# A change to a kernel

A Trainium2 kernel in Tile for eight cores. Each change is traced through the code before it is run; then its result is given, and at the end why.

## The inputs

From the reference program:

~~~python
kernel_name = 'mk_audio_tower_d1_tok_audfeat768_r4_4eade9'
~~~

The reference program's inputs, by name, type and shape, before any split over the cores:

~~~text
x: bfloat16 [128, 125, 192]
L0_tok_gamma: bfloat16 [192]
L0_tok_beta: bfloat16 [192]
L0_tok_w: bfloat16 [192]
L0_tok_b: bfloat16 [1]
L0_attn_w_qkv: bfloat16 [192, 2304]
L0_attn_w_out: bfloat16 [768, 192]
L0_attn_b_out: bfloat16 [192]
L0_ffn_shared_gate: bfloat16 [192, 384]
L0_ffn_shared_up: bfloat16 [192, 384]
L0_ffn_shared_down: bfloat16 [384, 192]
L0_ffn_routed_gate: bfloat16 [3, 192, 384]
L0_ffn_routed_up: bfloat16 [3, 192, 384]
L0_ffn_routed_down: bfloat16 [3, 384, 192]
L0_ffn_router_w: bfloat16 [192, 3]
L0_ffn_routing_bias: bfloat16 [3]
~~~

## The kernel

This version passes the check below.

~~~python
import numpy as np
import ml_dtypes
from contextlib import ExitStack
import concourse.bass as bass
import concourse.tile as tile
from concourse import mybir
BF = mybir.dt.bfloat16
F32 = mybir.dt.float32
ACT = mybir.ActivationFunctionType
ALU = mybir.AluOpType
AX = mybir.AxisListType
ET = mybir.EngineType
NB, NT, KP, D = 16, 125, 87, 192
H, DH, E, I = 12, 64, 3, 384
HP = H // 2
INNER = H * DH
GB = 4
NG = NB // GB
GT = GB * KP
CH = 116
NCH = GT // CH
EPS = 1e-5
NBLK = HP * GB
UB = 5
NU = (NBLK + UB - 1) // UB
TAB_A = "natural_log_exp_and_others"
TAB_B = "silu_and_others"
def input_shard_spec():
    return {"x": (("core_a", "core_b", "hbm"), None, None)}
def kernel(tc, ins, outs):
    nc = tc.nc
    out = outs[0]
    x = ins["x"]
    ident_np = np.eye(128, dtype=np.float32).astype(ml_dtypes.bfloat16)
    iota_np = np.broadcast_to(np.arange(KP, dtype=np.float32), (128, KP)).astype(ml_dtypes.bfloat16)
    cb_np = np.concatenate([ident_np, iota_np], axis=1)
    tri_np = np.where(np.arange(NT)[None, :] < np.arange(128)[:, None], -1e-30, 0.0).astype(np.float32)
    cb_d = nc.inline_tensor(np.ascontiguousarray(cb_np), name="cbf")
    tri_d = nc.inline_tensor(tri_np, name="ctri")
    with ExitStack() as es:
        cp = es.enter_context(tc.sbuf_pool(name="const", bufs=1))
        wk = es.enter_context(tc.sbuf_pool(name="work", bufs=2))
        pp = es.enter_context(tc.psum_pool(name="ps", bufs=4))
        es.enter_context(tc.manual_schedule(engines={ET.PE, ET.Activation}))
        TT = nc.vector.tensor_tensor
        STT = nc.vector.scalar_tensor_tensor
        TS = nc.vector.tensor_scalar
        MM = nc.tensor.matmul
        def ps(dtype=F32):
            return pp.tile([128, 2, 512 if dtype == F32 else 1024], dtype, name="ps2", tag="ps2")
        dma = nc.sync.dma_start
        cb = cp.tile([128, 128 + KP], BF, name="cb")
        tri = cp.tile([128, NT], F32, name="tri")
        x_sb = cp.tile([128, NB, D], BF, name="x_sb")
        gb = cp.tile([128, 3, D], BF, name="gb")
        b0 = cp.tile([128, 1], BF, name="b0")
        xv = x[:, :, :].rearrange("b n d -> n b d")
        def load_x(g):
            dma(out=x_sb[:NT, g * GB:(g + 1) * GB, :], in_=xv[:, g * GB:(g + 1) * GB, :])
        load_x(0)
        dma(out=gb[:, 0, :], in_=ins["L0_tok_gamma"][:].partition_broadcast(128))
        dma(out=gb[:, 1, :], in_=ins["L0_tok_w"][:].partition_broadcast(128))
        dma(out=cb[:, :], in_=cb_d[:, :])
        dma(out=tri[:, :], in_=tri_d[:, :])
        dma(out=gb[:, 2, :], in_=ins["L0_tok_beta"][:].partition_broadcast(128))
        dma(out=b0[:, :], in_=ins["L0_tok_b"][:].partition_broadcast(128))
        wqkv = cp.tile([128, 2, 3 * INNER], BF, name="wqkv")
        dma(out=wqkv[:, 0, :], in_=ins["L0_attn_w_qkv"][0:128, :])
        dma(out=wqkv[64:128, 1, :], in_=ins["L0_attn_w_qkv"][128:192, :])
        load_x(1)
        load_x(2)
        load_x(3)
        ident = cb[:, 0:128]
        iota = cb[:, 128:128 + KP]
        dma(out=x_sb[NT:NT + 1, :, :], in_=ins["L0_attn_b_out"][:].partition_broadcast(NB).unsqueeze(0))
        wout = cp.tile([128, HP, D], BF, name="wout")
        dma(out=wout[:, :, :], in_=ins["L0_attn_w_out"][:, :].rearrange("(a p) d -> p a d", p=128))
        rw = cp.tile([128, 3, E], BF, name="rw")
        rwd = ins["L0_ffn_router_w"]
        dma(out=rw[:, 0, :], in_=rwd[0:128, :])
        dma(out=rw[0:64, 1, :], in_=rwd[128:192, :])
        dma(out=rw[64:128, 1, :], in_=rwd[0:64, :])
        dma(out=rw[:, 2, :], in_=rwd[64:192, :])
        rb = cp.tile([128, E], BF, name="rb")
        dma(out=rb[:, :], in_=ins["L0_ffn_routing_bias"][:].partition_broadcast(128))
        wgu = cp.tile([128, 2, 2, 4, I], BF, name="wgu")
        for j, nm in enumerate(("gate", "up")):
            s = ins["L0_ffn_shared_" + nm]
            r = ins["L0_ffn_routed_" + nm]
            dma(out=wgu[:, 0, j, 0, :], in_=s[0:128, :])
            dma(out=wgu[0:64, 1, j, 0, :], in_=s[128:192, :])
            dma(out=wgu[:, 0, j, 1:4, :], in_=r[:, 0:128, :].rearrange("e k i -> k e i"))
            dma(out=wgu[0:64, 1, j, 1:4, :], in_=r[:, 128:192, :].rearrange("e k i -> k e i"))
        wd = cp.tile([128, 4, 3, D], BF, name="wd")
        dma(out=wd[:, 0, :, :], in_=ins["L0_ffn_shared_down"][:, :].rearrange("(a p) d -> p a d", p=128))
        dma(out=wd[:, 1:4, :, :].rearrange("p e a d -> p (e a) d"),
            in_=ins["L0_ffn_routed_down"][:, :, :].rearrange("e (a p) d -> p (e a) d", p=128))
        ones = cp.tile([128, 64], BF, name="ones")
        epst = cp.tile([128, 1], F32, name="epst")
        P = cp.tile([128, NB, 2 * CH + KP], BF, name="P")
        nc.gpsimd.memset(P[96:128, 0:GB, CH:CH + KP], 1.0)
        nc.gpsimd.memset(wqkv[0:64, 1, :].bitcast(F32), 0.0)
        nc.gpsimd.memset(ones[:, :], 1.0)
        nc.gpsimd.memset(epst[:, :], EPS)
        nc.gpsimd.memset(P[96:128, GB:, CH:CH + KP], 1.0)
        nc.gpsimd.memset(P[:, :, 0:CH], 0.0)
        nc.gpsimd.memset(P[:, :, CH + KP:], 0.0)
        nc.gpsimd.memset(wgu[64:128, 1, :, :, :].bitcast(F32), 0.0)
        nc.scalar.preload_act_table_set(TAB_A)
        gw = cp.tile([128, D], F32, name="gw")
        junk = cp.tile([128, D], F32, name="junk")
        gsum = cp.tile([128, 1], F32, name="gsum")
        bsum = cp.tile([128, 1], F32, name="bsum")
        csum = cp.tile([128, 1], F32, name="csum")
        STT(out=gw[:], in0=gb[:, 0, :], scalar=1.0, in1=gb[:, 1, :], op0=ALU.mult, op1=ALU.mult, accum_out=gsum[:])
        xn = cp.tile([128, NB, D], BF, name="xn")
        rank = cp.tile([128, NB], F32, name="rank")
        sc = cp.tile([128, NB], F32, name="sc")
        rstd = cp.tile([128, NB], F32, name="rstd")
        nmr = cp.tile([128, NB], F32, name="nmr")
        G = [dict() for _ in range(NG)]
        def moments(t, st, n):
            me, mo, ce, co = st[:n, :, 1], st[:n, :, 4], st[:n, :, 2], st[:n, :, 5]
            TT(out=t[:n, 0], in0=me, in1=mo, op=ALU.add)
            TT(out=t[:n, 1], in0=me, in1=mo, op=ALU.subtract)
            TT(out=t[:n, 2], in0=ce, in1=co, op=ALU.add)
            TT(out=t[:n, 1], in0=t[:n, 1], in1=t[:n, 1], op=ALU.mult)
            STT(out=t[:n, 3], in0=t[:n, 1], scalar=D / 4.0, in1=t[:n, 2], op0=ALU.mult, op1=ALU.add)
        def sel_a(g):
            bs = range(g * GB, (g + 1) * GB)
            gs = slice(g * GB, (g + 1) * GB)
            n = NT
            dot = wk.tile([128, GB], F32, name="dot")
            st = wk.tile([128, GB, 6], F32, name="st")
            for i, b in enumerate(bs):
                nc.vector.bn_stats(out=st[:n, i, :], in_=x_sb[:n, b, :])
            t = wk.tile([128, 10, GB], F32, name="tsm")
            moments(t, st, n)
            TS(out=t[:n, 4], in0=t[:n, 3], scalar1=1.0 / D, scalar2=EPS, op0=ALU.mult, op1=ALU.add)
            nc.scalar.activation(out=t[:n, 5], in_=t[:n, 4], func=ACT.Ln)
            nc.scalar.activation(out=t[:n, 6], in_=t[:n, 5], func=ACT.Exp, scale=-0.5)
            for i, b in enumerate(bs):
                STT(out=junk[:n], in0=x_sb[:n, b, :], scalar=1.0, in1=gw[:n], op0=ALU.mult, op1=ALU.mult,
                    accum_out=dot[:n, i:i + 1])
            if g == 0:
                STT(out=junk[:], in0=gb[:, 2, :], scalar=1.0, in1=gb[:, 1, :], op0=ALU.mult, op1=ALU.mult,
                    accum_out=bsum[:])
                TT(out=csum[:], in0=bsum[:], in1=b0[:], op=ALU.add)
            TT(out=t[:n, 7], in0=t[:n, 6], in1=t[:n, 6], op=ALU.mult)
            TT(out=t[:n, 7], in0=t[:n, 7], in1=t[:n, 4], op=ALU.mult)
            TS(out=t[:n, 7], in0=t[:n, 7], scalar1=-0.5, scalar2=1.5, op0=ALU.mult, op1=ALU.add)
            TT(out=rstd[:n, gs], in0=t[:n, 6], in1=t[:n, 7], op=ALU.mult)
            STT(out=nmr[:n, gs], in0=t[:n, 0], scalar=-0.5, in1=rstd[:n, gs], op0=ALU.mult, op1=ALU.mult)
            TT(out=t[:n, 8], in0=dot[:n, :], in1=rstd[:n, gs], op=ALU.mult)
            STT(out=t[:n, 9], in0=nmr[:n, gs], scalar=gsum[:n, 0:1], in1=t[:n, 8], op0=ALU.mult, op1=ALU.add)
            TS(out=sc[:n, gs], in0=t[:n, 9], scalar1=csum[:n, 0:1], scalar2=None, op0=ALU.add)
            s3 = wk.tile([128, 3, GB], BF, name="s3")
            nc.vector.tensor_copy(out=s3[:n, 0], in_=sc[:n, gs])
            TT(out=t[:n, 0], in0=sc[:n, gs], in1=s3[:n, 0], op=ALU.subtract)
            nc.vector.tensor_copy(out=s3[:n, 1], in_=t[:n, 0])
            TT(out=s3[:n, 2], in0=t[:n, 0], in1=s3[:n, 1], op=ALU.subtract)
            G[g]["s3"] = s3
            if g > 0:
                for i, b in enumerate(bs):
                    nc.gpsimd.tensor_scalar(out=xn[:n, b, :], in0=x_sb[:n, b, :], scalar1=rstd[:n, b:b + 1],
                                            scalar2=nmr[:n, b:b + 1], op0=ALU.mult, op1=ALU.add)
        def sel_b(g):
            bs = range(g * GB, (g + 1) * GB)
            n = NT
            s3 = G[g]["s3"]
            srow = ps()
            for i, b in enumerate(bs):
                for k in range(3):
                    MM(srow[:n, 0, i * n:(i + 1) * n], lhsT=s3[:n, k, i:i + 1].to_broadcast([n, n]),
                       rhs=ident[:n, :n], start=(k == 0), stop=(k == 2))
            if g == 0:
                for i, b in enumerate(bs):
                    nc.scalar.activation(out=xn[:n, b, :], in_=x_sb[:n, b, :], func=ACT.Identity,
                                         scale=rstd[:n, b:b + 1], bias=nmr[:n, b:b + 1])
            jk = wk.tile([128, NT], BF, name="jk")
            for i, b in enumerate(bs):
                STT(out=jk[:n], in0=srow[:n, 0, i * n:(i + 1) * n], scalar=sc[:n, b:b + 1], in1=tri[:n],
                    op0=ALU.subtract, op1=ALU.is_gt, accum_out=rank[:n, b:b + 1])
                TS(out=P[:n, b, CH:CH + KP], in0=iota[:n], scalar1=rank[:n, b:b + 1], scalar2=None, op0=ALU.is_equal)
        def sel_c(g):
            n = NT
            gx = ps()
            for i in range(GB):
                b = g * GB + i
                sl = slice(i * KP, (i + 1) * KP)
                MM(gx[:, 0, sl], lhsT=xn[:n, b, 0:128], rhs=P[:n, b, CH:CH + KP], start=True, stop=True)
                MM(gx[:, 1, sl], lhsT=xn[:n, b, 64:192], rhs=P[:n, b, CH:CH + KP], start=True, stop=True)
            G[g]["xnT"] = xnT = wk.tile([128, 2, GT], BF, name="xnT")
            nc.scalar.copy(out=xnT[:], in_=gx[:, :, 0:GT])
        def alloc_qkv(g):
            G[g]["qT"] = wk.tile([128, HP, GT], BF, name="qT")
            G[g]["kT"] = wk.tile([128, HP, GT], BF, name="kT")
            G[g]["V"] = wk.tile([128, GB, INNER], BF, name="V")
            G[g]["oT"] = wk.tile([128, HP, GT], BF, name="oT")
        def qk_unit(g, p):
            xnT = G[g]["xnT"]
            t = ps()
            for j in range(2):
                e0 = j * INNER + p * 128
                for k in range(2):
                    MM(t[:, j, 0:GT], lhsT=wqkv[:, k, e0:e0 + 128], rhs=xnT[:, k, :], start=(k == 0), stop=(k == 1))
            nc.scalar.copy(out=G[g]["qT"][:, p, :], in_=t[:, 0, 0:GT])
            nc.vector.tensor_copy(out=G[g]["kT"][:, p, :], in_=t[:, 1, 0:GT])
        def v_unit(g, b):
            xnT = G[g]["xnT"]
            bs = slice(b * KP, (b + 1) * KP)
            t = ps()
            for j in range(2):
                e0 = 2 * INNER + j * 384
                for k in range(2):
                    MM(t[:KP, j, 0:384], lhsT=xnT[:, k, bs], rhs=wqkv[:, k, e0:e0 + 384], start=(k == 0), stop=(k == 1))
            nc.scalar.copy(out=G[g]["V"][:KP, b, :].rearrange("p (a e) -> p a e", a=2), in_=t[:KP, :, 0:384])
        def qkv_units(g):
            alloc_qkv(g)
            return [lambda p=p: qk_unit(g, p) for p in range(HP)] + [lambda b=b: v_unit(g, b) for b in range(GB)]
        def at_r(g, u):
            qT, kT = G[g]["qT"], G[g]["kT"]
            blks = range(u * UB, min((u + 1) * UB, NBLK))
            nb = len(blks)
            T = ps()
            for i, blk in enumerate(blks):
                p, b = divmod(blk, GB)
                bs = slice(b * KP, (b + 1) * KP)
                for par in range(2):
                    r = slice(par * 64, par * 64 + 64)
                    MM(T[:KP, par, i * KP:(i + 1) * KP], lhsT=kT[r, p, bs], rhs=qT[r, p, bs], start=True, stop=True)
            at = wk.tile([128, 2, UB * KP], BF, name="at", bufs=3)
            nc.scalar.activation(out=at[:KP, :, 0:nb * KP], in_=T[:KP, :, 0:nb * KP], func=ACT.Exp, scale=DH ** -0.5)
            G[g]["at", u] = at
        def at_c(g, u):
            V, oT, at = G[g]["V"], G[g]["oT"], G[g]["at", u]
            blks = range(u * UB, min((u + 1) * UB, NBLK))
            w = len(blks) * KP
            O = ps()
            for i, blk in enumerate(blks):
                p, b = divmod(blk, GB)
                for par in range(2):
                    h = 2 * p + par
                    MM(O[par * 64:par * 64 + 64, 0, i * KP:(i + 1) * KP], lhsT=V[:KP, b, h * 64:(h + 1) * 64],
                       rhs=at[:KP, par, i * KP:(i + 1) * KP], start=True, stop=True)
            for par in range(2):
                MM(O[par * 64:par * 64 + 64, 1, 0:w], lhsT=ones[:KP, :], rhs=at[:KP, par, 0:w], start=True, stop=True)
            lz = wk.tile([128, UB * KP], F32, name="lz")
            rz = wk.tile([128, UB * KP], F32, name="rz")
            nc.scalar.activation(out=lz[:, 0:w], in_=O[:, 1, 0:w], func=ACT.Ln)
            nc.scalar.activation(out=rz[:, 0:w], in_=lz[:, 0:w], func=ACT.Exp, scale=-1.0)
            o0 = u * UB * KP
            TT(out=oT[:].rearrange("p a n -> p (a n)")[:, o0:o0 + w], in0=O[:, 0, 0:w], in1=rz[:, 0:w], op=ALU.mult)
        def attn_units(g):
            units = [lambda: (at_r(g, 0), at_r(g, 1))]
            for u in range(NU):
                def f(u=u):
                    at_c(g, u)
                    if u + 2 < NU:
                        at_r(g, u + 2)
                units.append(f)
            return units
        def wout_units(g):
            hp = ps()
            h = wk.tile([128, NCH, D], F32, name="h")
            st = wk.tile([128, NCH, 6], F32, name="st2")
            G[g]["h"], G[g]["st2"] = h, st
            n = CH
            def unit(c):
                hs = hp[:n, c // 2, (c % 2) * D:(c % 2 + 1) * D]
                t0 = g * GT + c * CH
                bl = list(range(t0 // KP, (t0 + CH - 1) // KP + 1))
                for i, b in enumerate(bl):
                    o = CH + t0 - b * KP
                    MM(hs, lhsT=P[:NT + 1, b, o:o + CH], rhs=x_sb[:NT + 1, b, :], start=(i == 0), stop=False)
                for p in range(HP):
                    MM(hs, lhsT=G[g]["oT"][:, p, c * CH:(c + 1) * CH], rhs=wout[:, p, :], start=False, stop=(p == HP - 1))
                nc.scalar.copy(out=h[:n, c, :], in_=hs)
                nc.vector.bn_stats(out=st[:n, c, :], in_=hs)
            return [lambda c=c: unit(c) for c in range(NCH)]
        def ln2(g):
            n = CH
            h, st = G[g]["h"], G[g]["st2"]
            t = wk.tile([128, 8, NCH], F32, name="tsm2")
            moments(t, st, n)
            nc.scalar.activation(out=t[:n, 4], in_=t[:n, 3], func=ACT.Ln, scale=1.0 / D, bias=epst[:n, 0:1])
            nc.scalar.activation(out=t[:n, 5], in_=t[:n, 4], func=ACT.Exp, scale=-0.5)
            STT(out=t[:n, 6], in0=t[:n, 0], scalar=-0.5, in1=t[:n, 5], op0=ALU.mult, op1=ALU.mult)
            hf = wk.tile([128, NCH, D], F32, name="hf", bufs=1)
            hn = wk.tile([128, NCH, 2 * D], BF, name="hn", bufs=1)
            G[g]["hn"] = hn
            for c in range(NCH):
                TS(out=hf[:n, c, :], in0=h[:n, c, :], scalar1=t[:n, 5, c:c + 1], scalar2=t[:n, 6, c:c + 1],
                   op0=ALU.mult, op1=ALU.add)
            nc.scalar.copy(out=hn[:n, :, 0:D], in_=hf[:n])
            TT(out=hn[:n, :, D:], in0=hf[:n], in1=hn[:n, :, 0:D], op=ALU.subtract)
        def tr(g):
            n = CH
            hn = G[g]["hn"]
            tp = ps(BF)
            for k in range(3):
                for c in range(NCH):
                    o = (k % 2) * GT + c * CH
                    nc.tensor.transpose(tp[:, k // 2, o:o + CH], in_=hn[:n, c, k * 128:(k + 1) * 128],
                                        identity=ident[:n, :n])
            G[g]["hnT"] = hnT = wk.tile([128, 3, GT], BF, name="hnT")
            nc.vector.tensor_copy(out=hnT[:, 0:2, :], in_=tp[:, 0, 0:2 * GT].rearrange("p (a t) -> p a t", a=2))
            nc.vector.tensor_copy(out=hnT[:, 2, :], in_=tp[:, 1, 0:GT])
        def router(g):
            n = CH
            hnT = G[g]["hnT"]
            lp = ps()
            for c in range(NCH):
                for k in range(3):
                    MM(lp[:n, 0, c * E:(c + 1) * E], lhsT=hnT[:, k, c * CH:(c + 1) * CH], rhs=rw[:, k, :],
                       start=(k == 0), stop=(k == 2))
            r = wk.tile([128, 4, NCH, E], F32, name="r")
            m = wk.tile([128, 2, NCH, 1], F32, name="m")
            TT(out=r[:n, 0], in0=lp[:n, 0, 0:NCH * E].rearrange("p (c e) -> p c e", c=NCH),
               in1=rb[:n].unsqueeze(1).to_broadcast([n, NCH, E]), op=ALU.add)
            nc.scalar.activation(out=r[:n, 1], in_=r[:n, 0], func=ACT.Exp, scale=-1.0)
            TS(out=r[:n, 1], in0=r[:n, 1], scalar1=1.0, scalar2=None, op0=ALU.add)
            nc.vector.reciprocal(out=r[:n, 0], in_=r[:n, 1])
            nc.vector.tensor_reduce(out=m[:n, 0], in_=r[:n, 0], axis=AX.X, op=ALU.min)
            TT(out=r[:n, 1], in0=r[:n, 0], in1=m[:n, 0].to_broadcast([n, NCH, E]), op=ALU.not_equal)
            TT(out=m[:n, 1], in0=r[:n, 1, :, 1:2], in1=r[:n, 1, :, 2:3], op=ALU.mult)
            kp = r[:n, 2]
            TS(out=kp[:, :, 0:1], in0=m[:n, 1], scalar1=-1.0, scalar2=1.0, op0=ALU.mult, op1=ALU.add)
            STT(out=kp[:, :, 1:2], in0=m[:n, 1], scalar=1.0, in1=r[:n, 1, :, 2:3], op0=ALU.add, op1=ALU.subtract)
            nc.vector.tensor_copy(out=kp[:, :, 2:3], in_=r[:n, 1, :, 2:3])
            TT(out=r[:n, 1], in0=kp, in1=r[:n, 0], op=ALU.mult)
            nc.vector.tensor_reduce(out=m[:n, 0], in_=r[:n, 1], axis=AX.X, op=ALU.add)
            nc.vector.reciprocal(out=m[:n, 1], in_=m[:n, 0])
            G[g]["cw"] = cw = wk.tile([128, NCH, E], F32, name="cw")
            TT(out=cw[:n], in0=r[:n, 1], in1=m[:n, 1].to_broadcast([n, NCH, E]), op=ALU.mult)
        def gu_units(g):
            G[g]["hT"] = hT = wk.tile([128, 4, 3, GT], BF, name="hT")
            hnT = G[g]["hnT"]
            def unit(e, it):
                gu = ps()
                for j in range(2):
                    for k in range(2):
                        MM(gu[:, j, 0:GT], lhsT=wgu[:, k, j, e, it * 128:(it + 1) * 128], rhs=hnT[:, k, :],
                           start=(k == 0), stop=(k == 1))
                sg = wk.tile([128, GT], BF, name="sg")
                nc.scalar.activation(out=sg[:], in_=gu[:, 0, 0:GT], func=ACT.Silu)
                TT(out=hT[:, e, it, :], in0=gu[:, 1, 0:GT], in1=sg[:], op=ALU.mult)
            return [lambda e=e, it=it: unit(e, it) for e in range(4) for it in range(3)]
        def dn_units(g):
            hT, h, cw = G[g]["hT"], G[g]["h"], G[g]["cw"]
            n = CH
            y = wk.tile([128, NCH, D], BF, name="y")
            def unit(c):
                dn = ps()
                for e in range(4):
                    for it in range(3):
                        MM(dn[:n, e // 2, (e % 2) * D:(e % 2 + 1) * D], lhsT=hT[:, e, it, c * CH:(c + 1) * CH],
                           rhs=wd[:, e, it, :], start=(it == 0), stop=(it == 2))
                a = wk.tile([128, D], F32, name="a")
                TT(out=a[:n], in0=dn[:n, 0, 0:D], in1=h[:n, c, :], op=ALU.add)
                for e in range(1, 4):
                    STT(out=(y[:n, c, :] if e == 3 else a[:n]), in0=dn[:n, e // 2, (e % 2) * D:(e % 2 + 1) * D],
                        scalar=cw[:n, c, e - 1:e], in1=a[:n], op0=ALU.mult, op1=ALU.add)
            return [lambda c=c: unit(c) for c in range(NCH)] + [lambda: send(g, y)]
        def send(g, y):
            ev = cp.tile([128, 8, NCH * D], BF, name=f"ev{g}")
            with tc.collective(replica_groups=[list(range(8))], shared_outs=[ev[:CH]], sems=1) as cc:
                (recv,) = cc.sems
                inc = cc.remote_dma_broadcast_einops(ev[:CH], y[:CH].rearrange("p c d -> p (c d)"), remote_sem=recv,
                                                     repeat="R p f -> S p R f")
                cc.wait_inc(recv, inc, acquire=[ev[:CH]])
            ov = out[:, :, :].rearrange("b k d -> (b k) d").rearrange("(r g c p) d -> g r p c d", r=8, g=NG, c=NCH)
            for r in range(8):
                dma(out=ov[g, r], in_=ev[:CH, r, :].rearrange("p (c d) -> p c d", c=NCH))
        def merge(a, b):
            na, nb = len(a), len(b)
            j = 0
            for i, f in enumerate(a):
                f()
                while j < nb and (j + 1) * na <= (i + 1) * nb:
                    b[j]()
                    j += 1
            for f in b[j:]:
                f()
        sel_a(0)
        sel_b(0)
        sel_c(0)
        sel_a(1)
        q0 = qkv_units(0)
        for f in q0[:8]:
            f()
        sel_b(1)
        for f in q0[8:]:
            f()
        sel_c(1)
        nxt = qkv_units(1)
        fill = nxt[:5]
        nxt = nxt[5:]
        for g in range(NG):
            merge(attn_units(g), fill)
            for f in wout_units(g):
                f()
            ln2(g)
            if g + 2 < NG:
                sel_a(g + 2)
            k = 6 if len(nxt) > 6 else len(nxt)
            for f in nxt[:k]:
                f()
            tr(g)
            if g + 2 < NG:
                sel_b(g + 2)
            router(g)
            nc.scalar.preload_act_table_set(TAB_B)
            merge(gu_units(g), nxt[k:])
            if g + 2 < NG:
                sel_c(g + 2)
            nc.scalar.preload_act_table_set(TAB_A)
            nxt = qkv_units(g + 2) if g + 2 < NG else []
            fill = dn_units(g)
        for f in fill:
            f()
~~~

## The check

Each version is built for the chip and then run in the instruction-level simulator with its race detector on. The run must end, and the outputs must be finite and agree with the reference within bounds. A version can fail by a data race, a semaphore race, a deadlock, NaN or inf, wrong values, a read of memory that it has not written, or a refusal by the build. The simulator fills memory that was never written with NaN and refuses most reads of bytes that still belong to an earlier tile. Tile gives a tile its slot at its first write; tiles of one tag take their slots in the order in which the code first writes them, while other ready work may be reordered; a deadlock over slots is found when the kernel is built.

## Change 1, to the kernel above

~~~diff
--- before.py
+++ after.py
@@ -25,6 +25,7 @@
 NU = (NBLK + UB - 1) // UB
 TAB_A = "natural_log_exp_and_others"
 TAB_B = "silu_and_others"
+LIM = 60.0
 def input_shard_spec():
     return {"x": (("core_a", "core_b", "hbm"), None, None)}
 def kernel(tc, ins, outs):
@@ -102,6 +103,8 @@
         nc.gpsimd.memset(wqkv[0:64, 1, :].bitcast(F32), 0.0)
         nc.gpsimd.memset(ones[:, :], 1.0)
         nc.gpsimd.memset(epst[:, :], EPS)
+        acc = cp.tile([128, UB * KP], F32, name="acc")
+        nc.gpsimd.memset(acc[:, :], 0.0)
         nc.gpsimd.memset(P[96:128, GB:, CH:CH + KP], 1.0)
         nc.gpsimd.memset(P[:, :, 0:CH], 0.0)
         nc.gpsimd.memset(P[:, :, CH + KP:], 0.0)
@@ -249,6 +252,9 @@
             rz = wk.tile([128, UB * KP], F32, name="rz")
             nc.scalar.activation(out=lz[:, 0:w], in_=O[:, 1, 0:w], func=ACT.Ln)
             nc.scalar.activation(out=rz[:, 0:w], in_=lz[:, 0:w], func=ACT.Exp, scale=-1.0)
+            lq = wk.tile([128, UB * KP], F32, name="lq")
+            nc.gpsimd.tensor_tensor(out=lq[:, 0:w], in0=lz[:, 0:w], in1=lz[:, 0:w], op=ALU.mult)
+            nc.gpsimd.tensor_tensor(out=acc[:, 0:w], in0=lq[:, 0:w], in1=acc[:, 0:w], op=ALU.add)
             o0 = u * UB * KP
             TT(out=oT[:].rearrange("p a n -> p (a n)")[:, o0:o0 + w], in0=O[:, 0, 0:w], in1=rz[:, 0:w], op=ALU.mult)
         def attn_units(g):
@@ -260,6 +266,45 @@
                         at_r(g, u + 2)
                 units.append(f)
             return units
+        def attn_max(g, b):
+            qT, kT, V, oT = (G[g][k] for k in ("qT", "kT", "V", "oT"))
+            bs = slice(b * KP, (b + 1) * KP)
+            w = 3 * KP
+            for hf in range(2):
+                S = ps()
+                for j in range(3):
+                    for par in range(2):
+                        r = slice(par * 64, par * 64 + 64)
+                        MM(S[:KP, par, j * KP:(j + 1) * KP], lhsT=qT[r, hf * 3 + j, bs], rhs=kT[r, hf * 3 + j, bs],
+                           start=True, stop=True)
+                nm = wk.tile([128, 2, 3], BF, name="nm", bufs=1)
+                nc.vector.tensor_reduce(out=nm[:KP], in_=S[:KP, :, 0:w].rearrange("p a (j m) -> p a j m", j=3),
+                                        axis=AX.X, op=ALU.max, negate=True)
+                T = ps()
+                for par in range(2):
+                    for j in range(3):
+                        MM(T[:KP, par, j * KP:(j + 1) * KP], lhsT=nm[:KP, par, j:j + 1].to_broadcast([KP, KP]),
+                           rhs=ident[:KP, :KP], start=(j == 0), stop=False, skip_group_check=True)
+                for j in range(3):
+                    for par in range(2):
+                        r = slice(par * 64, par * 64 + 64)
+                        MM(T[:KP, par, j * KP:(j + 1) * KP], lhsT=kT[r, hf * 3 + j, bs], rhs=qT[r, hf * 3 + j, bs],
+                           start=False, stop=True, skip_group_check=True)
+                at = wk.tile([128, 2, UB * KP], BF, name="at", bufs=3)
+                nc.scalar.activation(out=at[:KP, :, 0:w], in_=T[:KP, :, 0:w], func=ACT.Exp, scale=DH ** -0.5)
+                O = ps()
+                for j in range(3):
+                    for par in range(2):
+                        h = 2 * (hf * 3 + j) + par
+                        MM(O[par * 64:par * 64 + 64, 0, j * KP:(j + 1) * KP], lhsT=V[:KP, b, h * 64:(h + 1) * 64],
+                           rhs=at[:KP, par, j * KP:(j + 1) * KP], start=True, stop=True)
+                for par in range(2):
+                    MM(O[par * 64:par * 64 + 64, 1, 0:w], lhsT=ones[:KP, :], rhs=at[:KP, par, 0:w],
+                       start=True, stop=True)
+                rz = wk.tile([128, UB * KP], F32, name="rz")
+                nc.vector.reciprocal(out=rz[:, 0:w], in_=O[:, 1, 0:w])
+                TT(out=oT[:, hf * 3:hf * 3 + 3, bs], in0=O[:, 0, 0:w].rearrange("p (j n) -> p j n", j=3),
+                   in1=rz[:, 0:w].rearrange("p (j n) -> p j n", j=3), op=ALU.mult)
         def wout_units(g):
             hp = ps()
             h = wk.tile([128, NCH, D], F32, name="h")
@@ -346,10 +391,11 @@
                 nc.scalar.activation(out=sg[:], in_=gu[:, 0, 0:GT], func=ACT.Silu)
                 TT(out=hT[:, e, it, :], in0=gu[:, 1, 0:GT], in1=sg[:], op=ALU.mult)
             return [lambda e=e, it=it: unit(e, it) for e in range(4) for it in range(3)]
-        def dn_units(g):
+        def dn_units(g, last=False):
             hT, h, cw = G[g]["hT"], G[g]["h"], G[g]["cw"]
             n = CH
-            y = wk.tile([128, NCH, D], BF, name="y")
+            y = wk.tile([128, NCH * D + 2], BF, name="y")
+            yv = y[:, 0:NCH * D].rearrange("p (c d) -> p c d", c=NCH)
             def unit(c):
                 dn = ps()
                 for e in range(4):
@@ -359,19 +405,26 @@
                 a = wk.tile([128, D], F32, name="a")
                 TT(out=a[:n], in0=dn[:n, 0, 0:D], in1=h[:n, c, :], op=ALU.add)
                 for e in range(1, 4):
-                    STT(out=(y[:n, c, :] if e == 3 else a[:n]), in0=dn[:n, e // 2, (e % 2) * D:(e % 2 + 1) * D],
+                    STT(out=(yv[:n, c, :] if e == 3 else a[:n]), in0=dn[:n, e // 2, (e % 2) * D:(e % 2 + 1) * D],
                         scalar=cw[:n, c, e - 1:e], in1=a[:n], op0=ALU.mult, op1=ALU.add)
-            return [lambda c=c: unit(c) for c in range(NCH)] + [lambda: send(g, y)]
-        def send(g, y):
-            ev = cp.tile([128, 8, NCH * D], BF, name=f"ev{g}")
-            with tc.collective(replica_groups=[list(range(8))], shared_outs=[ev[:CH]], sems=1) as cc:
+            us = [lambda c=c: unit(c) for c in range(NCH)]
+            if last:
+                return [lambda: flag(y)] + us + [lambda: send(g, y, NCH * D + 2)]
+            return us + [lambda: send(g, y)]
+        def flag(y):
+            am = wk.tile([128, 1], F32, name="am", bufs=1)
+            nc.vector.tensor_reduce(out=am[:], in_=acc[:], axis=AX.X, op=ALU.max)
+            TS(out=y[:CH, NCH * D:], in0=am[:CH].to_broadcast([CH, 2]), scalar1=LIM * LIM, scalar2=0.0, op0=ALU.is_lt, op1=ALU.is_equal)
+        def send(g, y, w=NCH * D):
+            ev = G[g]["ev"]
+            with tc.collective(replica_groups=[list(range(8))], shared_outs=[ev[:CH, :, 0:w]], sems=1) as cc:
                 (recv,) = cc.sems
-                inc = cc.remote_dma_broadcast_einops(ev[:CH], y[:CH].rearrange("p c d -> p (c d)"), remote_sem=recv,
+                inc = cc.remote_dma_broadcast_einops(ev[:CH, :, 0:w], y[:CH, 0:w], remote_sem=recv,
                                                      repeat="R p f -> S p R f")
-                cc.wait_inc(recv, inc, acquire=[ev[:CH]])
+                cc.wait_inc(recv, inc, acquire=[ev[:CH, :, 0:w]])
             ov = out[:, :, :].rearrange("b k d -> (b k) d").rearrange("(r g c p) d -> g r p c d", r=8, g=NG, c=NCH)
             for r in range(8):
-                dma(out=ov[g, r], in_=ev[:CH, r, :].rearrange("p (c d) -> p c d", c=NCH))
+                dma(out=ov[g, r], in_=ev[:CH, r, 0:NCH * D].rearrange("p (c d) -> p c d", c=NCH))
         def merge(a, b):
             na, nb = len(a), len(b)
             j = 0
@@ -382,6 +435,8 @@
                     j += 1
             for f in b[j:]:
                 f()
+        for g in range(NG):
+            G[g]["ev"] = cp.tile([128, 8, NCH * D + 2], BF, name=f"ev{g}")
         sel_a(0)
         sel_b(0)
         sel_c(0)
@@ -416,6 +471,35 @@
                 sel_c(g + 2)
             nc.scalar.preload_act_table_set(TAB_A)
             nxt = qkv_units(g + 2) if g + 2 < NG else []
+            if g == NG - 1:
+                break
             fill = dn_units(g)
+        fill = dn_units(NG - 1, True)
         for f in fill:
             f()
+        bp = ps()
+        MM(bp[:1, 0, 0:8], lhsT=ones[:CH, 0:1], rhs=G[NG - 1]["ev"][:CH, :, NCH * D:NCH * D + 1].rearrange("p r o -> p (r o)"),
+           start=True, stop=True)
+        bad = cp.tile([1, 1], mybir.dt.int32, name="bad")
+        nbf = cp.tile([1, 1], F32, name="nbf")
+        nc.vector.tensor_reduce(out=nbf[:], in_=bp[:1, 0, 0:8], axis=AX.X, op=ALU.add)
+        nc.vector.tensor_copy(out=bad[:], in_=nbf[:])
+        nbad = nc.values_load(bad[:1, :1], min_val=0, max_val=8 * 128)
+        with tc.If(nbad > 0):
+            for g in range(NG):
+                sel_c(g)
+                for f in qkv_units(g):
+                    f()
+                for b in range(GB):
+                    attn_max(g, b)
+                for f in wout_units(g):
+                    f()
+                ln2(g)
+                tr(g)
+                router(g)
+                nc.scalar.preload_act_table_set(TAB_B)
+                for f in gu_units(g):
+                    f()
+                nc.scalar.preload_act_table_set(TAB_A)
+                for f in dn_units(g):
+                    f()
~~~

### Trace

1. The diff, hunk by hunk.
- `LIM = 60.0`: a constant.
- `acc`: const tile [128, 435] F32, zeroed on gpsimd.
- `at_c`: new tag `lq` (bufs 2) and two gpsimd operations over `lz` and `acc`.
- `attn_max`: new function; tag `nm` (bufs 1), three `ps2` tiles per half, `at`, `rz`, `oT`.
- `dn_units`: `y` becomes [128, 578], view `yv`, parameter `last`.
- `flag`: tag `am`, writes y[:116, 576:578].
- `send`: `ev` comes from G, with width `w`.
- `ev` tiles: made before `sel_a(0)`, now [128, 8, 578].
- Tail: break at g = 3, `dn_units(NG - 1, True)`, then `bp`, `nbf`, `bad`, `values_load`, and `tc.If` with a full recomputation.

2. `acc`. `nc.gpsimd.memset(acc[:, :], 0.0)` covers all 128 partitions and 435 columns. NBLK = 24, UB = 5, NU = 5. Units 0 to 3 have w = 435 and unit 4 has w = 348. Does each `lq` read find written `lz`? `lz[:, 0:w]` is written over all partitions from O[:, 1, 0:w]. That bank is filled by the two `ones` matmuls at partitions 0-63 and 64-127, so it is. `lq[:, 0:w]` is written before `acc` reads it. Both operations are SBUF to SBUF on gpsimd, which is legal, since no PSUM operand appears. The in-place `acc` keeps the same partitions, so each Q7 core reads only its own 16, and Tile also records the read-after-write.

3. Slots of `lz`. With 2 slots, the third `at_c` writes `lz` only after the gpsimd product of the first has read it. Can the gpsimd queue wait on something later on Activation? Its other loop work is the `xn` tensor_scalar of `sel_a(g + 2)`, traced after all attention units of g, and the sends. That `xn` needs rstd, hence the Ln/Exp on Activation, which come after the attention in fixed order. The products depend only on earlier `lz`. The send's `y` depends on dn matmuls and vector work traced before it. No cycle appears.

4. Space. Const, in bytes: cb 430, tri 500, x_sb 6144, gb 1152, wqkv 9216, wout 2304, wgu 12288, wd 4608, P 10208, gw and junk 1536, xn 6144, four ev at 9248 = 36992, acc 1740, small ones under 1 KiB; near 94 KB. Work, two slots: xnT 1392, qT/kT/oT 12528, V 6144, lz/rz/lq 5220, h 2304, hnT 2088, hT 8352, y 1156, sg 696, a 768, small ones near 750; about 83 KB. Then `at` 5220, hf and hn 4608. The total is near 187 KB, well under the usable 208 KiB.

5. Width of `y` and `ev`. For g = 0, 1, 2 w = 576: the source y[:116, 0:576] is fully written by three units through `yv`, and the destination is ev[:116, :, 0:576]. Columns 576:578 stay unwritten in ev0 to ev2. Does anything read them? The output DMA takes `ev[:CH, r, 0:NCH * D]`, and `bp` reads only G[3]["ev"]. For g = 3 w = 578, and `flag(y)` runs first in `fill`, so both extra columns are written before the send. The row pitch is 1156 bytes, a multiple of the element size.

6. `flag`. `am` is [128, 1], a max over `acc`, which is complete because attention of g = 3 was traced earlier. `am[:CH].to_broadcast([CH, 2])` matches the output [116, 2]. is_lt against 3600 gives 1 for a small value, and is_equal 0.0 turns it to 0. A NaN in `am` would give 0, then 1, and so count as bad. With Z near 87, ln Z is near 4.5, its square near 20, and 20 additions per column give near 400, below 3600. The expected flag is 0.

7. Tail matmul. lhsT is ones[:116, 0:1], so M = 1; rhs is [116, 8] with step 578. `cc.wait_inc(recv, inc, acquire=[ev[:CH, :, 0:w]])` orders the arrival before the read. The output bp[:1, 0, 0:8] lies in one bank with start=True. The vector reduce takes one PSUM input and writes F32; the copy to int32 is exact, since the sum is at most 8 × 116 = 928, within 1024. All cores receive the same eight flags, so they branch alike. `bad` is written before `values_load`.

8. Is the branch built soundly, even if skipped? `sel_c(g)` reads `xn` and `P`, const tiles never overwritten. `qkv_units(g)` makes fresh tiles. In `attn_max`, S uses banks par 0 and 1; each row half goes to its own bank. `tensor_reduce` with max takes [87, 2, 3, 87] to [87, 2, 3]; a max rounds once and does not accumulate, though its bf16 output could meet a builder check that is not printed.

9. T in `attn_max`. For par 0: j = 0 start=True, j = 1, 2 start=False, skip_group_check. The Trainium skill's PSUM page says first_mm clears bits across the whole bank over the written quadrants, so j = 1, 2 overwrite and the later kT/qT products accumulate. The columns are disjoint. The broadcast lhsT times ident gives -max of query n in column n, the softmax shift along queries. The K = 87 matmul and the later K = 64 one at partition 64 share bank 1; MATMULs start and complete in program order, as the TensorE page says, except for concurrency between different row tiles, and here the row ranges 0-86 and 64-127 overlap. For par 0 the ranges 0-86 and 0-63 overlap too.

10. Slots inside the branch. S, T, O take three of four `ps2` slots, each released by its reader (S by the reduce, T by the exp, O by reciprocal and TT). `nm` with one slot is freed by T's matmuls. `oT` is filled by 2 halves × 4 blocks, all 6 × 348 columns. `hp` is first written in unit 0 and no other `ps2` tile is taken before its third unit ends. No deadlock over slots.

11. Second sends. Each reuses `ev` of its group, which has output DMAs and, for g = 3, `bp` as earlier readers. The collective names it in shared_outs, and its readiness exchange should cover peers. Whether the builder accepts a collective inside `tc.If`, with manual order for PE and Activation, is not in the printed lines; nothing shows a refusal. Output WAW in DRAM is tracked.

12. Weighing. No fault was followed to a failure. What remains open is refusal by the build over the collective in the conditional or the bf16 max, and, more weakly, a hang there. The riskiest new access is the read of the flag columns of ev3 by the `bp` matmul; `cc.wait_inc(... acquire=[ev[:CH, :, 0:w]])` with w = 578, together with `flag(y)` first in the list, closes it. The forecast is a pass.

Verdict before the run: it passes the check (chance of passing: 69 in 100).

### Result

The version passed the check.

## Why change 1 passed

A near version read memory that it had not written, or went out of bounds:

~~~text
concourse.bass_interp.WorkerFailure: Worker process crashed during simulation: 1 (exit code 1), 2 (exit code 1), 3 (exit code 1), 4 (exit code 1), 5 (exit code 1), 6 (exit code 1), 7 (exit code 1), 8 (exit code 1)
Worker 1 raised RuntimeError: Attempt to read data for sbuf tensor y_2350 (id: 255) accessed memory that's partially uninitialized
(The other workers' errors are in this exception's `raised`, and on stderr.)
~~~

From that version to this one:

~~~diff
--- before.py
+++ after.py
@@ -415,5 +415,5 @@
             am = wk.tile([128, 1], F32, name="am", bufs=1)
             nc.vector.tensor_reduce(out=am[:], in_=acc[:], axis=AX.X, op=ALU.max)
-            TS(out=y[:CH, NCH * D:NCH * D + 1], in0=am[:CH], scalar1=LIM * LIM, scalar2=0.0, op0=ALU.is_lt, op1=ALU.is_equal)
+            TS(out=y[:CH, NCH * D:], in0=am[:CH].to_broadcast([CH, 2]), scalar1=LIM * LIM, scalar2=0.0, op0=ALU.is_lt, op1=ALU.is_equal)
         def send(g, y, w=NCH * D):
             ev = G[g]["ev"]
~~~

The easiest place to break is the last group's send. With `last` it calls `send(g, y, NCH * D + 2)`, so the broadcast source is `y[:CH, 0:w]` with w = 578, on 116 partitions.

The three units write columns 0 to 575 through `yv`. Columns 576 and 577 have one writer, `flag(y)`, whose output `y[:CH, NCH * D:]` with `am[:CH].to_broadcast([CH, 2])` fills both. `[lambda: flag(y)] + us + ...` puts it ahead of the send.

The near version wrote only `y[:CH, NCH * D:NCH * D + 1]`. Column 577 then had no writer, and its send still read it; the message names `y_2350` as partially uninitialized. `bp` uses only column 576, but the send reads all 578.

On the receiving side, `cc.wait_inc` holds no engine. It makes later accesses to the acquired buffer wait, and `acquire=[ev[:CH, :, 0:w]]` includes the column that `bp` reads. The other sends use w = 576, so their unwritten pair is never read.

The deciding rule comes from the message: every byte that this send reads from `y` must be written. The run shows that the build accepts the `tc.If` arm. Whether the arm executed is not shown.

On a chip. No chip run of this version is shown, and a pass in the simulator leaves that open.

The trace in hindsight. The forecast was right. Step 5 decided it: "both extra columns are written before the send". Step 7 closes the receive side.

Step 6 is false in "20 additions per column": columns 0 to 347 get 5 × 4 = 20, but columns 348 to 434 get 4 × 4 = 16, since unit 4 has w = 348. The bound below 3600 is unaffected. Its "Z near 87" is a guess about the inputs. Step 4 is off in "small ones near 750": the small two-slot work tiles add up to 918 bytes per slot, and the total near 187 KB still stands.

Step 11 rested on "should cover peers" for the readiness exchange. The result settles the doubts of steps 8 and 11 about a refusal: the bf16 max and the collective inside `tc.If` both build. The values that `attn_max` computes stay not run, as far as is shown.

To carry over. When extra columns are appended to a tile that is sent whole, compare the width of the send with the union of the writes, column by column; padding that no consumer uses is still read by the transfer.
